# A change to a kernel

A Trainium2 kernel in raw Bass. Each change is traced through the code before it is run; then its result is given, and at the end why.

## The inputs

From the reference program:

~~~python
kernel_name = 'mk_xattn_ffn_d1_seqx_r2_b9cb98'
~~~

The reference program's inputs, by name, type and shape:

~~~text
x: float32 [16, 512, 512]
ctx_1024: float32 [16, 120, 512]
L0_xattn_Wq: float32 [512, 512]
L0_xattn_Wk: float32 [512, 512]
L0_xattn_Wv: float32 [512, 512]
L0_xattn_Wo: float32 [512, 512]
L0_ffn_w_gate: float32 [1536, 512]
L0_ffn_w_up: float32 [1536, 512]
L0_ffn_w_down: float32 [512, 1536]
~~~

## The kernel

This version passes the check below. Parts that the changes do not touch are left out, as marked.

~~~python
import numpy as np
import concourse.bass as bass
from concourse import mybir
from contextlib import ExitStack
FP32 = mybir.dt.float32
FP16 = mybir.dt.float16
I16 = mybir.dt.int16
I32 = mybir.dt.int32
ALU = mybir.AluOpType
ACT = mybir.ActivationFunctionType
AX = mybir.AxisListType
B, S, D, NH, SK, F = 16, 512, 512, 16, 120, 1536
NO = F // 128
NU = 4 * B
NC = 3 * B
QMAX = 32767.0
QS = 4.0
MS = 64.0
SM_SCALE = 1.0 / (float(np.sqrt(32.0)) * QS * QS)
TOP = 16384.0
# ... lines 21 to 27 stand in the diff
NW, ND, NJ = 36, 12, 36
NCONST = 8
def kv_at(s):
    first = sum(n for t, n in KV_STEPS.items() if t < s)
    return range(first, first + KV_STEPS.get(s, 0))
def rotations():
    out = []
    for s in range(-1, NU):
        if s >= 0:
            out.append(("q", s))
        out += [("k", i) for i in kv_at(s) if i % 8 < 4]
    return out
ROTS = rotations()
# ... lines 41 to 49 stand in the diff
    with stack:
        def sem(name):
            return stack.enter_context(nc.semaphore(name))
        def sems(name, n):
            return [sem(f"{name}{i}") for i in range(n)]
        def sbuf(st, name, shape, dt=FP32):
            return st.enter_context(nc.sbuf_tensor(name, shape, dt))
        def sbufs(st, name, n, shape, dt=FP32):
            return [sbuf(st, f"{name}{i}", shape, dt) for i in range(n)]
        PB = stack.enter_context(nc.psum_tensor("banks", [128, 8, 512], FP32))
        bank = [PB[:, i, :] for i in range(8)]
        BQ_, BO_, BP_, BS_ = bank[4], bank[5], bank[6], bank[7]
        id32 = sbuf(stack, "id32", [128, 128])
        amx = sbuf(stack, "amx", [128, 64])
        mv2 = sbuf(stack, "mv2", [128, 64, 2])
        rs2 = sbuf(stack, "rs2", [128, 64])
# ... lines 66 to 70 left out
        XC = sbuf(stack, "XC", [128, 2, 4, 512], FP16)
        XD = sbufs(stack, "XD", 2, [128, 2, 4, 512], FP16)
        WT0 = W0[:].rearrange("p (t a k o) -> p t a k o", t=NO, a=2, k=4)
# ... lines 74 to 77 left out
        s_wld = sems("s_wld", 4)
# ... lines 79 to 106 left out
        s_qe = sem("s_qe")
        s_qw = sems("s_qw", 2)
        s_rm1 = sem("s_rm1")
        s_rm2 = sem("s_rm2")
        s_radd = sem("s_radd")
        s_sm = sem("s_sm")
        s_mx = sem("s_mx")
        s_mt = sem("s_mt")
        s_mte = sem("s_mte")
        s_c1 = sem("s_c1")
        s_p = sem("s_p")
        s_pv = sem("s_pv")
        s_sum = sem("s_sum")
        s_a = sem("s_a")
        s_rc = sem("s_rc")
        s_rg = sem("s_rg")
# ... lines 123 to 129 stand in the diff
        s_xr = sems("s_xr", 2)
        s_o = sem("s_o")
        s_x1 = sem("s_x1")
        s_x1d = sems("s_x1d", 2)
        s_st2 = sem("s_st2")
        s_mv2 = sem("s_mv2")
        s_rs2 = sem("s_rs2")
        s_da = sem("s_da")
        s_ld = sems("s_ld", 2)
        s_jld = sems("s_jld", 3)
        s_wv1 = sem("s_wv1")
        s_wv2 = sem("s_wv2")
        s_ds = sem("s_ds")
        s_dap = sem("s_dap")
        s_dun = sem("s_dun")
        s_dt = sem("s_dt")
# ... lines 146 to 150 left out
        s_xl = sems("s_xl", 2)
# ... lines 152 to 155 left out
        s_xb = sems("s_xb", 2)
        s_xo = sems("s_xo", 2)
# ... lines 158 to 161 left out
        s_ob = sems("s_ob", 3)
        s_gr = sem("s_gr")
        s_gl = sems("s_gl", 2)
        s_gq = sem("s_gq")
        s_gqd = sems("s_gqd", 2)
# ... lines 167 to 175 left out
        s_al = sems("s_al2", 3)
        s_bl = sems("s_bl", 3)
# ... lines 178 to 188 left out
        s_dxr = sems("s_dxr", 2)
        s_dy = sem("s_dy")
        s_dyd = sems("s_dyd", 2)
        s_g = sem("s_g")
        s_ga = sem("s_ga")
        st = stack.enter_context(ExitStack())
        WQ = sbuf(st, "WQ", [128, 2, 4, 512], FP16)
        WO = XC
# ... lines 197 to 200 left out
        wpart = (WK, WV, WQ, WO)
# ... lines 202 to 212 left out
        vun = sbuf(st, "vun", [128, 4])
        qsc = sbuf(st, "qsc", [128, 1])
        X, ST = XA[0], XA[1][:].rearrange("p j d -> p (j d)").bitcast(FP16).rearrange("p (a j d) -> p a j d", a=2, j=4)
        XT = [a[:].rearrange("p a j (k t) -> p a j k t", t=128) for a in XD]
        KR = [W0[:, 3840 * g:3840 * g + 3840].bitcast(FP32).rearrange("p (c n) -> p c n", c=4) for g in range(3)]
        KR.append(sbuf(st, "KR3", [128, 4, 4 * SK]))
        V = sbuf(st, "V", [128, B, 512])
        QE, QW = sbufs(st, "QE", 2, [128, 512]), sbufs(st, "QW", 2, [128, 512])
        QR = sbufs(st, "QR", 8, [128, 512])
        MX = sbuf(st, "MX", [128, 4, 4, 32])
        MT = sbuf(st, "MT", [128, 512], FP16)
        P = sbuf(st, "P", [128, 4, 512])
        A = sbuf(st, "A", [128, 6, 512])
        RC = sbuf(st, "RC", [128, 512])
        RG = sbuf(st, "RG", [128, 64])
        RB = sbufs(st, "RB", 2, [128, 512])
        AH = sbufs(st, "AH", 2, [128, 2, 4, 512], FP16)
        XR, X1 = [RX[:, i, :] for i in range(2)], [RX[:, 2 + i, :] for i in range(2)]
        st1, mv1 = sbufs(st, "st1", 2, [128, 4, 6]), sbufs(st, "mv1", 2, [128, 4, 2])
        rs1 = sbufs(st, "rs1", 2, [128, 8])
        st2 = sbuf(st, "st2", [128, 4, 6])
        xmx, xmn = sbuf(st, "xmx", [128, 64]), sbuf(st, "xmn", [128, 64])
        def qe(n):
            return (QE[0], QE[1], QR[6], QR[7])[n] if n < 4 else QE[n % 2]
        f32 = lambda a: a.rearrange("p a k n -> p (a k n)").bitcast(FP32).rearrange("p (k n) -> p k n", k=4)
        WLD = [A[:, 0:4, :], P[:], f32(XD[1][:]), RX[:]]
        CX = f32(AH[0][:])
        CS = AH[1]
# ... lines 241 to 246 stand in the diff
        w_li = RW[:, 1024:1280].bitcast(I16)
        w_hl = RW[:, 1280:1792].bitcast(FP16).rearrange("p (a n) -> p a n", a=2)
        w_sc = [RW[:, 1792:1858], RW[:, 1858:1924]]
        def w_source(k):
            if k < 24:
                return (w_gate, w_up)[k // 12][(k % 12) * 128:(k % 12 + 1) * 128, :]
            r, c = divmod(k - 24, 3)
            return w_down[r * 128:(r + 1) * 128, c * 512:(c + 1) * 512]
        def w_home(k):
            return wt_d[k // 12, k % 12]
        def x1_rows(b):
            return x[b].rearrange("(p j) d -> p j d", j=4)
        def kv_bank(i):
            return 5 if i >= 29 or i % 2 == 0 else 6
        def kv_empty(e, i):
            if i % 8 < 4:
                e.wait_ge(s_qe, ROT["k", i] + 1)
# ... lines 264 to 277 left out
            if g == 1:
                e.wait_ge(s_wlo, 2)
            if g == 2:
                e.wait_ge(s_v, 4)
            e.dma_start_transpose(CT4[g].rearrange("p a j (k t) -> p (a j k) t", t=128),
                                  CS[:].rearrange("p a j d -> p (a j d)")).then_inc(s_ct, 16)
        def sp_x_load(e, b):
            if b:
                e.wait_ge(s_xlo, 2 * b)
            e.dma_start(X[:], x1_rows(b)).then_inc(s_x, 16)
        def sp_x_turn(e, b):
            e.wait_ge(s_xlo, 2 * b + 2)
            if b == 1:
                e.wait_ge(s_wlo, 3)
            if b >= 2:
# ... lines 293 to 305 stand in the diff
            e.wait_ge(s_cx, 16)
            e.dma_start(WLD[0], wk.rearrange("(k p) e -> p k e", p=128)).then_inc(s_wld[0], 16)
            sp_x_load(e, 0)
            e.wait_ge(s_wld[0], 16)
            e.dma_start(WLD[1], wv.rearrange("(k p) e -> p k e", p=128)).then_inc(s_wld[1], 16)
            for a, t in ((ck, cosk), (sk, sink)):
                e.dma_start(a[:], t).then_inc(s_tab, 16)
            e.dma_start(WLD[2], wq.rearrange("(k p) e -> p k e", p=128)).then_inc(s_wld[2], 16)
            for a, t in ((cq, cosq), (sq, sinq)):
                e.dma_start(a[:], t).then_inc(s_tab, 16)
            sp_ctx_turn(e, 0)
            sp_ctx_load(e, 1)
            sp_swap(e, 0, 4 * SK)
            sp_swap(e, 1, 4 * SK)
            sp_x_turn(e, 0)
            sp_x_load(e, 1)
            sp_ctx_turn(e, 1)
            sp_ctx_load(e, 2)
            sp_swap(e, 2, 4 * SK)
# ... lines 325 to 350 stand in the diff
                    if i % 8 < 4:
                        sp_swap(e, ROT["k", i], 4 * SK)
                if s == 0:
                    sp_ctx_turn(e, 2)
                    sp_ctx_load(e, 3)
                if s == 3:
                    sp_ctx_turn(e, 3)
# ... lines 358 to 366 stand in the diff
                    sp_x_load(e, b + 2)
                for k in range(12):
                    if w_step(k) == s:
                        if k == 0:
                            e.wait_ge(s_v, 16)
                        if k >= 2:
                            e.wait_ge(s_wl, k - 1)
                        e.dma_start(w_ld[k % 2], w_source(k)).then_inc(s_ld[k % 2], 16)
# ... lines 375 to 382 stand in the diff
                                          wt_d[0, t].rearrange("o a i -> o (a i)")).then_inc(s_wt0, 16)
                if s == 64:
                    for i in range(2):
                        if i == 0:
                            e.wait_ge(s_xlo, 2 * B)
                        else:
                            e.wait_ge(s_xt, 16 * B)
                        e.wait_ge(s_x1d[0], 32 * (i + 1))
                        e.wait_ge(s_x1d[1], 32 * (i + 1))
                        e.dma_start(XA[i][:], x1_d[i]).then_inc(s_xl[i], 16)
        def pe_amax(e, n):
            if n == 0:
                e.wait_ge(s_id, 16)
            e.wait_ge(s_am, n + 1)
            e.transpose(PB[0:1, AMAX_BANK[n], 0:128], amc[:, n:n + 1], id32[:]).then_inc(s_at, 1)
# ... lines 398 to 402 left out
        def pe_kv(e, i):
            g, r = divmod(i, 8)
            pk = bank[kv_bank(i)]
# ... lines 406 to 422 left out
        def pe_scores(e, u):
            b, c = divmod(u, 4)
            g0, bb = divmod(b, 4)
            if u + 4 < NU:
                e.wait_ge(s_mx, u + 5)
            else:
                e.wait_ge(s_mx, NU)
                e.wait_ge(s_p, u)
            if c == 0:
                e.wait_ge(s_mte, b + 1)
            if u == 0:
                e.wait_ge(s_sel, 2)
            for g in range(4):
                e.matmul(PB[0:SK, g, :], KR[g0][32 * g:32 * g + 32, c, bb * SK:(bb + 1) * SK], QR[u % 8][32 * g:32 * g + 32, :],
# ... lines 437 to 439 left out
            t.then_inc(s_c1, 1)
        def pe_queries(e, u):
            b, c = divmod(u, 4)
            if u % 4 == 3 and u >= 7:
                e.wait_ge(s_mte, (u - 3) // 4)
            elif u:
                e.wait_ge(s_qe, ROT["q", u - 1] + 1)
# ... lines 447 to 457 left out
        def pe_largest(e, u):
            b, c = divmod(u, 4)
            g0, bb = divmod(b, 4)
            e.wait_ge(s_radd, ROT["q", u] + 1)
            e.wait_ge(s_radd, ROT["k", 8 * g0 + c] + 1)
            if u >= 5:
                e.wait_ge(s_p, u - 4)
            elif u:
                e.wait_ge(s_mx, u)
            if u == 0:
                e.wait_ge(s_cu, 12)
            for j in range(4):
                for g in range(4):
                    t = e.matmul(PB[:, g, j * SK:(j + 1) * SK], QR[u % 8][32 * g:32 * g + 32, j * 128:(j + 1) * 128],
                                 KR[g0][32 * g:32 * g + 32, c, bb * SK:(bb + 1) * SK], start=True, stop=True)
            t.then_inc(s_sm, 1)
        def pe_turn_largest(e, b):
            e.wait_ge(s_qe, ROT["q", min(NU - 1, 4 * b + 6)] + 1)
            e.wait_ge(s_mx, 4 * b + 4)
            for j in range(4):
                t = e.transpose(BQ_[:, j * 128:(j + 1) * 128], MX[:, j, :, :].rearrange("p g r -> p (g r)"), id32[:])
# ... lines 479 to 485 stand in the diff
                e.wait_ge(s_vu, 3)
            if j == 0:
                e.wait_ge(s_alo, 4 * b + 4)
# ... lines 489 to 495 stand in the diff
        def pe_values(e, u):
            b, c = divmod(u, 4)
            e.wait_ge(s_p, u + 1)
            if u:
                e.wait_ge(s_a, u)
            else:
                kv_empty(e, 27)
            if c == 0:
                e.wait_ge(s_ve, b + 1)
            for g in range(4):
                h = 4 * c + g
                t = e.matmul(BP_[32 * g:32 * g + 32, :], V[0:SK, b, h * 32:h * 32 + 32], P[0:SK, g, :], start=True, stop=True)
            t.then_inc(s_pv, 1)
            if c == 0 and b >= 1:
                e.wait_ge(s_rc, b)
# ... lines 511 to 513 left out
        def pe_attention(e):
# ... lines 515 to 529 left out
            for s in range(NSTEP):
                b, c = divmod(s, 4)
                kv = list(kv_at(s))
                amax = {0: 5, 2: 6, 9: 7, 10: 8}.get(s)
                if 0 <= s - 7 < NU:
                    pe_scores(e, s - 7)
                if s < NU:
                    pe_queries(e, s)
                if amax is not None:
                    if amax == 7:
                        kv_empty(e, 31)
                    pe_amax(e, amax)
                for i in kv[:1]:
                    pe_kv(e, i)
                if 0 <= s - 2 < NU:
                    pe_largest(e, s - 2)
                if amax is not None:
                    pe_amax_all(e, amax)
                if c == 2 and 0 <= b - 1 < B:
# ... lines 549 to 556 stand in the diff
            e.wait_ge(s_wsc, 2 * n + 2)
            if n == 3:
                e.wait_ge(s_k, 16)
            e.activation(wpart[n][:, 0, :, :], WLD[n], ACT.Copy, scale=wsc[:, n, 3:4]).then_inc(s_whi, 1)
        def act_ctx(e, g):
            e.wait_ge(s_cu, 4 * g + 2)
            if g == 0:
                e.wait_ge(s_const, NCONST)
            else:
                e.wait_ge(s_ct, 16 * g)
            e.activation(CS[0:SK, 0, :, :], CX[0:SK], ACT.Copy, scale=cun[0:SK, g, 1:2]).then_inc(s_chi, 1)
        def act_rope_in(e, n):
            if n >= 4:
                before = n - 4 if n < 6 else n - 2
                e.wait_ge(s_rm1, before + 1)
                e.wait_ge(s_qw[n % 2], 32 * (before // 2 + 1))
        def act_kv(e, i):
            g, r = divmod(i, 8)
            if r < 4:
                n = ROT["k", i]
# ... lines 577 to 579 left out
                e.activation(qe(n)[:, 0:4 * SK], bank[kv_bank(i)][:, 0:4 * SK], ACT.Copy, scale=cun[:, g, 2:3]).then_inc(s_qe, 1)
            else:
                e.wait_ge(s_v, 4 * g + r - 3)
                e.wait_ge(s_cu, 4 * g + 4)
                e.activation(V[0:SK, 4 * g + r - 4, :], bank[kv_bank(i)][0:SK, :], ACT.Copy, scale=cun[0:SK, g, 3:4]).then_inc(s_ve, 1)
# ... lines 585 to 595 left out
        def act_attention(e):
# ... lines 597 to 608 left out
            for s in range(NSTEP):
                b, c = divmod(s, 4)
                kv = list(kv_at(s))
                u = s - 7
                if 0 <= u < NU:
                    e.wait_ge(s_c1, u + 1)
# ... lines 615 to 619 left out
                if s < NU:
                    n = ROT["q", s]
# ... lines 622 to 630 left out
                for u in normal_at(s):
                    nb, nc_ = divmod(u, 4)
                    e.wait_ge(s_an, u + 1)
                    if nb >= 2:
                        e.wait_ge(s_o, 4 * (nb - 2) + 4)
                    elif u == 0:
                        e.wait_ge(s_v, 16)
                        e.wait_ge(s_ct, 64)
                    e.activation(AH[nb % 2][:, 0, nc_, :], A[:, u % 6, :], ACT.Copy).then_inc(s_ah, 1)
                if c == 2 and 0 <= b - 1 < B:
                    e.wait_ge(s_mt, b)
                    if b >= 2:
                        e.wait_ge(s_c1, 4 * (b - 2) + 4)
                    e.activation(MT[:], BQ_, ACT.Copy, scale=1.0 / MS).then_inc(s_mte, 1)
# ... lines 645 to 654 left out
                for k in range(12):
                    if w_step(k) + 2 == s:
                        e.wait_ge(s_wx, 2 * k + 2)
                        if k >= 1:
                            e.wait_ge(s_ws, 16 * k)
                        e.activation(w_hl[:, 0, :], w_ld[k % 2], ACT.Copy).then_inc(s_wh, 1)
                u = s - 7
                if 0 <= u < NU:
                    e.wait_ge(s_pv, u + 1)
                    if u >= 6:
                        e.wait_ge(s_alo, u - 5)
                    elif u == 0:
                        e.wait_ge(s_wlo, 1)
                    e.activation(A[:, u % 6, :], BP_, ACT.Copy).then_inc(s_a, 1)
                if c == 2 and 0 <= b - 2 < B:
                    e.wait_ge(s_sum, 4 * (b - 2) + 4)
# ... lines 671 to 676 stand in the diff
        def dve_ctx_max(e, g):
            e.wait_ge(s_cx, 16 * (g + 1))
            if g == 0:
                e.wait_ge(s_const, NCONST)
            n = AMAX.index(f"ctx{g}")
            e.tensor_reduce(amc[0:SK, n:n + 1], CX[0:SK], AX.XY, ALU.max, apply_absolute_value=True).then_inc(s_am, 1)
        def dve_ctx_unit(e, g):
            n = AMAX.index(f"ctx{g}")
            e.wait_ge(s_ab, n + 1)
            e.tensor_scalar(cun[:, g, 0:1], PB[:, AMAX_BANK[n], 128:129], 1.0 / TOP, 1e-30, ALU.mult, ALU.max).then_inc(s_cu, 1)
            e.wait_ge(s_cu, 4 * g + 1)
            e.reciprocal(cun[:, g, 1:2], cun[:, g, 0:1]).then_inc(s_cu, 1)
        def dve_ctx_low(e, g):
            e.wait_ge(s_chi, g + 1)
            e.wait_ge(s_cu, 4 * g + 2)
            e.scalar_tensor_tensor(CS[0:SK, 1, :, :].rearrange("p j d -> p (j d)"), CX[0:SK].rearrange("p j d -> p (j d)"),
# ... lines 693 to 713 left out
        def dve_rope_add(e, n):
            what, i = ROTS[n]
            e.wait_ge(s_rm2, n + 1)
            if what == "q":
                e.tensor_tensor(QR[i % 8][:], QR[i % 8][:], QW[n % 2][:], ALU.add).then_inc(s_radd, 1)
            else:
                g, r = divmod(i, 8)
                e.tensor_tensor(KR[g][:, r, :], KR[g][:, r, :], QW[n % 2][:, 0:4 * SK], ALU.add).then_inc(s_radd, 1)
        def dve_x_stats(e, b):
            e.wait_ge(s_x, 16 * (b + 1))
            if b >= 2:
                e.wait_ge(s_lmv, b - 1)
            for j in range(4):
                e.bn_stats(st1[b % 2][:, j, :], X[:, j, :]).then_inc(s_lst, 1)
            e.wait_ge(s_lst, 4 * b + 4)
            if b >= 2:
                e.wait_ge(s_lnb, b - 1)
            for j in range(4):
                t = e.bn_aggr(mv1[b % 2][:, j, :], st1[b % 2][:, j, :])
            t.then_inc(s_lmv, 1)
        def dve_x_shift(e, b):
            q = rs1[b % 2]
            e.wait_ge(s_lrs, 2 * b + 2)
            e.scalar_tensor_tensor(q[:, 4:8], mv1[b % 2][:, :, 0], -1.0, q[:, 0:4], ALU.mult, ALU.mult).then_inc(s_lnb, 1)
        def dve_x_low(e, b):
            for h in range(2):
# ... lines 740 to 745 stand in the diff
        def dve_w_scale(e, k, ld, s_, n, q):
            e.wait_ge(s_, n)
            if k >= 2:
                e.wait_ge(s_wx, 2 * k - 2)
            e.tensor_reduce(q[:, 0:16], v3(ld), AX.X, ALU.max, apply_absolute_value=True).then_inc(s_wv1, 1)
            e.wait_ge(s_wv1, k + 1)
            e.tensor_scalar(q[:, 16:32], q[:, 0:16], 1.0 / 7.0, 1e-12, ALU.mult, ALU.max).then_inc(s_wv2, 1)
            e.wait_ge(s_wv2, 6 * k + 1)
            e.tensor_reduce(q[:, 64:65], q[:, 16:32], AX.X, ALU.max).then_inc(s_wv2, 1)
            e.wait_ge(s_wv2, 6 * k + 2)
            e.tensor_scalar(uns[:, k:k + 1], q[:, 64:65], 1.0 / WTOP, None, ALU.mult).then_inc(s_wv2, 1)
            e.wait_ge(s_wv2, 6 * k + 3)
            e.reciprocal(q[:, 65:66], uns[:, k:k + 1]).then_inc(s_wv2, 1)
            e.wait_ge(s_wv2, 6 * k + 4)
            e.tensor_scalar(q[:, 48:64], q[:, 16:32], q[:, 65:66], None, ALU.mult).then_inc(s_wv2, 1)
            e.reciprocal(q[:, 32:48], q[:, 16:32]).then_inc(s_wv2, 1)
# ... lines 762 to 768 left out
        def dve_attention(e):
# ... lines 770 to 772 left out
            e.tensor_scalar(selM[:], m4[:].unsqueeze(2).to_broadcast([128, 4, SK]), -MS, None, ALU.mult).then_inc(s_sel, 1)
# ... lines 774 to 793 left out
            dve_w_max(e, 2)
            dve_ctx_low(e, 1)
            dve_amax(e, 4)
            dve_w_unit_of(e, 2)
            e.wait_ge(s_wsc, 5)
            e.tensor_scalar(qsc[:], wsc[:, 2, 2:3], 1.0 / XS, None, ALU.mult).then_inc(s_qsc, 1)
            dve_rope_add(e, 0)
            dve_rope_add(e, 1)
            dve_w_low(e, 2)
            dve_rope_add(e, 2)
            dve_ctx_max(e, 2)
            dve_amax(e, 5)
            dve_ctx_unit(e, 2)
            dve_kv_units(e, 2)
            dve_x_stats(e, 1)
# ... lines 809 to 823 stand in the diff
                    dve_rope_add(e, ROT["q", s - 1])
                    for i in kv_at(s - 1):
# ... lines 826 to 836 stand in the diff
                        e.wait_ge(s_mv2, ob)
# ... lines 838 to 848 stand in the diff
                if 0 <= u < NU:
                    mb, mc = divmod(u, 4)
                    e.wait_ge(s_sm, u + 1)
                    if u == 0:
                        e.wait_ge(s_const, NCONST)
                    if mc == 0 and mb:
                        e.wait_ge(s_mt, mb)
                    e.tensor_reduce(MX[:, :, :, mc].rearrange("p j g -> p g j"),
                                    PB[:, 0:4, 0:4 * SK].rearrange("p g (j s) -> p g j s", j=4), AX.X, ALU.max).then_inc(s_mx, 1)
                if s == 0:
                    dve_ctx_low(e, 2)
                if s == 1:
                    dve_ctx_max(e, 3)
                if s == 2:
                    dve_ctx_unit(e, 3)
                    dve_kv_units(e, 3)
# ... lines 865 to 871 left out
                    dve_v_max(e, 3)
                    e.wait_ge(s_vmx, 4)
                    e.tensor_reduce(amc[:, 8:9], vmx[:], AX.X, ALU.max).then_inc(s_am, 1)
                if s == 10:
                    e.wait_ge(s_ab, 9)
                    e.tensor_scalar(vun[:, 0:1], PB[:, AMAX_BANK[8], 128:129], 1.0 / TOP, 1e-30, ALU.mult, ALU.max).then_inc(s_vu, 1)
                    e.wait_ge(s_vu, 1)
                    e.reciprocal(vun[:, 1:2], vun[:, 0:1]).then_inc(s_vu, 1)
                    e.wait_ge(s_wsc, 7)
                    e.tensor_scalar(vun[:, 2:3], vun[:, 0:1], wsc[:, 3, 2:3], None, ALU.mult).then_inc(s_vu, 1)
                    dve_w_low(e, 3)
                if c == 3 and 0 <= b - 2 < B:
                    e.wait_ge(s_rl, 16 * (b - 1))
                    if b == 2:
                        e.wait_ge(s_vu, 2)
# ... lines 887 to 892 stand in the diff
                    dve_x_low(e, b + 1)
                if c == 3 and 2 <= b + 2 < B:
                    dve_x_stats(e, b + 2)
                for k in range(12):
                    if w_step(k) + 1 == s:
                        q = w_sc[k % 2]
                        dve_w_scale(e, k, w_ld[k % 2], s_ld[k % 2], 16 * (k // 2 + 1), q)
                        dve_w_levels(e, k, w_ld[k % 2], w_li, q[:, 32:48], q[:, 48:64])
                if s in (68, 69):
                    dve_normal(e, s - 68)
            e.wait_ge(s_rs2, 2 * B)
            e.tensor_tensor(xmx[:], xmx[:], mv2[:, :, 0], ALU.subtract).then_inc(s_da, 1)
            e.tensor_tensor(xmn[:], mv2[:, :, 0], xmn[:], ALU.subtract).then_inc(s_da, 1)
            e.wait_ge(s_da, 2)
            e.tensor_tensor(xmx[:], xmx[:], xmn[:], ALU.max).then_inc(s_da, 1)
# ... lines 908 to 915 left out
            e.wait_ge(s_x1d[0], 16 * (NU // 2))
            e.wait_ge(s_x1d[1], 16 * (NU // 2))
            e.tensor_scalar(uns[:, 0:12], uns[:, 0:12], gm[:, 0:1], None, ALU.mult).then_inc(s_g, 1)
        def pool_rope_cosine(e, n):
            what, i = ROTS[n]
            if what == "q":
                v, to, cc = (lambda a: a[:]), QR[i % 8][:], cq[:]
            else:
                v = lambda a: a[:, 0:4 * SK].rearrange("p (b s) -> p b s", b=4)
                to = KR[i // 8][:, i % 8, :].rearrange("p (b s) -> p b s", b=4)
                cc = ck[:].unsqueeze(1).to_broadcast([128, 4, SK])
# ... lines 927 to 929 left out
            if what == "q" and i >= 8:
                e.wait_ge(s_c1, i - 7)
            e.tensor_tensor(to, v(qe(n)), cc, ALU.mult).then_inc(s_rm1, 1)
        def pool_rope_sine(e, n):
            what, i = ROTS[n]
            if what == "q":
                v, ss = (lambda a: a[:]), sq[:]
            else:
                v, ss = (lambda a: a[:, 0:4 * SK].rearrange("p (b s) -> p b s", b=4)), sk[:].unsqueeze(1).to_broadcast([128, 4, SK])
            e.wait_ge(s_qw[n % 2], 32 * (n // 2 + 1))
            e.tensor_tensor(v(QW[n % 2]), v(QW[n % 2]), ss, ALU.mult).then_inc(s_rm2, 1)
        def pool_deviation(e, b):
# ... lines 942 to 945 left out
            e.tensor_scalar(q[:, 0:4], mv1[b % 2][:, :, 1], 1e-5, 1.0, ALU.add, ALU.mult).then_inc(s_lrs, 1)
            e.wait_ge(s_lrs, 2 * b + 1)
            e.tensor_tensor(q[:, 0:4], q[:, 0:4], mh[:], ALU.pow).then_inc(s_lrs, 1)
        def pool_attention(e):
# ... lines 950 to 957 left out
            e.wait_ge(s_const, 7)
            e.memset(AH[1][96:128].rearrange("p a j d -> p (a j d)").bitcast(FP32), 0.0).then_inc(s_const, 1)
            e.wait_ge(s_const, NCONST)
            pool_deviation(e, 0)
            pool_rope_cosine(e, 0)
            pool_rope_sine(e, 0)
            pool_rope_cosine(e, 1)
            pool_rope_sine(e, 1)
            pool_rope_cosine(e, 2)
            pool_rope_sine(e, 2)
            pool_deviation(e, 1)
            pool_rope_cosine(e, 3)
            pool_rope_sine(e, 3)
            for s in range(NSTEP):
                b, c = divmod(s, 4)
# ... lines 973 to 992 stand in the diff
                    e.wait_ge(s_rs2, 2 * ob + 1)
                    e.tensor_tensor(q, q, mh[:], ALU.pow).then_inc(s_rs2, 1)
                for k in range(12):
                    if w_step(k) + 2 == s:
                        e.wait_ge(s_wh, k + 1)
                        e.tensor_tensor(w_hl[:, 1, :], w_ld[k % 2], w_hl[:, 0, :], ALU.subtract).then_inc(s_wl, 1)
            e.wait_ge(s_g, 1)
            e.partition_all_reduce(gm[:, 15:16], gm[:, 14:15], 128, bass.bass_isa.ReduceOp.max).then_inc(s_ga, 1)
        def dve_normal(e, i):
            e.wait_ge(s_xl[i % 2], 16 * (i // 2 + 1))
            e.wait_ge(s_rs2, 2 * i + 2)
            for j in range(4):
                e.tensor_scalar(XA[i % 2][:, j, :], XA[i % 2][:, j, :], mv2[:, 4 * i + j, 0:1], rs2[:, 4 * i + j:4 * i + j + 1],
                                ALU.subtract, ALU.mult).then_inc(s_qn, 1)
        st.close()
# ... lines 1008 to 1011 left out
        st = stack.enter_context(ExitStack())
        WT = [WT0, sbuf(st, "WT1", [128, NO, 2, 4, 128], FP16)]
        XI = XD[0][:, 0, :, :].bitcast(I16)
        XB = sbufs(st, "XB", 2, [128, 2, 4, 4, 128], FP16)
        OB = sbufs(st, "OB", 3, [128, 4, 512])
# ... lines 1017 to 1057 left out
        def sp_gate(e):
# ... lines 1059 to 1062 left out
            for i in range(B):
                if i + 1 < B:
                    sp_levels(e, i + 1)
                if i + 2 < B:
                    e.wait_ge(s_qi, i + 1)
                    e.dma_start(XA[i % 2][:], x1_d[i + 2]).then_inc(s_xl[i % 2], 16)
                for m in range(3 * i, 3 * i + 3):
# ... lines 1070 to 1073 left out
                    if 16 <= m < 16 + NO:
# ... lines 1075 to 1080 left out
        def pe_product(e, w, i, ot):
            k = 12 * B * w + NO * i + ot
            pk = bank[k % 8]
            if ot == 0:
                e.wait_ge(s_xb[i % 2], 16 * (8 * w + i // 2 + 1))
                if i == 0:
                    e.wait_ge((s_wt0, s_wt1)[w], 16 * NO)
            if k >= 8:
                e.wait_ge(s_ev, k - 7)
            for kk in range(4):
                for wa, xa in THREE:
                    t = e.matmul(pk[:].rearrange("p (j t) -> p j t", j=4), WT[w][:, ot, wa, kk, :], XB[i % 2][:, xa, :, kk, :],
                                 start=(kk == 0 and wa == 0 and xa == 0), stop=(kk == 3 and wa == 1))
            t.then_inc(s_mm, 1)
        def pe_gate(e):
            for i in range(B):
                for ot in range(NO):
                    pe_product(e, 0, i, ot)
        def act_evict(e, w, i, ot):
            k = 12 * B * w + NO * i + ot
            n, r = divmod(k, 4)
# ... lines 1102 to 1109 left out
            e.activation(OB[n % 3][:, r, :], bank[k % 8][:], ACT.Copy, scale=uns[:, 12 * w + ot:12 * w + ot + 1]).then_inc(s_ev, 1)
        def act_gate(e):
            e.wait_ge(s_g, 4)
            for i in range(B):
                for ot in range(NO):
# ... lines 1115 to 1135 left out
        def dve_job(e, t):
# ... lines 1137 to 1142 left out
            elif k is None:
# ... lines 1144 to 1183 left out
        def pool_gate(e):
# ... lines 1185 to 1191 left out
            for t in range(NJ):
# ... lines 1193 to 1196 left out
                elif m == ND - 1:
# ... lines 1198 to 1217 left out
        def sp_up(e):
# ... lines 1219 to 1221 left out
            for i in range(B):
                for ot in range(NO):
# ... lines 1224 to 1226 left out
                    if ot == 1 and i == 0:
                        e.wait_ge(s_mm, 12 * B)
                        for t in range(NO):
# ... lines 1230 to 1248 left out
        def pe_up(e):
            for i in range(B):
                for ot in range(NO):
# ... lines 1252 to 1266 left out
        def act_up(e):
            for i in range(B):
                for ot in range(NO):
# ... lines 1270 to 1272 left out
                    elif m and ot % 4 == 0 and m + 1 < NC:
# ... lines 1274 to 1283 left out
        def dve_up(e):
            for i in range(B):
                for ot in range(NO):
# ... lines 1287 to 1289 left out
                    elif m and r == 2 and m + 1 < NC:
                        dve_gated(e, m + 1)
                    n = NC + m
                    ob = OB[n % 3]
                    if r == 3 and m < NC - 1:
                        e.wait_ge(s_ev, 4 * n + 4)
                        e.tensor_reduce(amu[:, m:m + 1], flat(ob[:]), AX.X, ALU.max, apply_absolute_value=True).then_inc(s_ur, 1)
                        e.wait_ge(s_pr, m + 1)
                        e.tensor_reduce(amf[:, 4 * m:4 * m + 4], PR[:], AX.X, ALU.max, apply_absolute_value=True).then_inc(s_prm, 1)
                    if m == NC - 1:
                        e.wait_ge(s_ev, 4 * n + r + 1)
                        e.tensor_reduce(amu[:, m + r:m + r + 1], ob[:, r, :], AX.X, ALU.max, apply_absolute_value=True).then_inc(s_ur, 1)
                        e.wait_ge(s_gs, NC)
                        e.wait_ge(s_prm, m)
                        e.tensor_tensor(PR[:, r, :], GS[m % 2][:, r * 512:(r + 1) * 512], ob[:, r, :], ALU.mult).then_inc(s_prd, 1)
# ... lines 1305 to 1336 left out
        st = stack.enter_context(ExitStack())
# ... lines 1338 to 1342 left out
        OH = sbufs(st, "OH", 2, [128, 2, NO, 512], FP16)
# ... lines 1344 to 1357 left out
        def one_sp(e):
            rb, rk = e.alloc_register("rb"), e.alloc_register("rk")
            e.reg_load(rb, mi[0:1, 1:2])
            e.reg_load(rk, mi[0:1, 2:3])
            vb = e.snap(rb, min_val=0, max_val=15)
# ... lines 1363 to 1395 left out
        def looks(e, name, look, sem_, inc_, m, n):
# ... lines 1397 to 1400 left out
            with e.If_ne(r[3], 0):
                if n == 1:
                    look(e, m)
                else:
                    for k in range(4):
                        looks(e, name, look, sem_, inc_, m + k * (n // 4), n // 4)
            with e.Else():
                e.sem_inc(sem_, inc_ * n)
        def choose(e, name, one, look, sem_, inc_):
            with e.If_eq(regs[name][4], 1):
                one(e)
            with e.Else():
# ... lines 1413 to 1415 left out
                for m in range(0, NC, 16):
                    looks(e, name, look, sem_, inc_, m, 16)
        def sp_down(e):
# ... lines 1419 to 1422 left out
            for i in range(B):
                if i >= 2:
                    e.wait_ge(s_dy, 4 * (i - 2) + 4)
                elif i == 1:
                    e.wait_ge(s_lv, 5 * NC)
                e.dma_start(XRd[i % 2][:], x1_d[i]).then_inc(s_dxr[i % 2], 16)
# ... lines 1429 to 1434 left out
        def pe_rows(e, i, j, c):
            k = 4 * i + j
            pk = bank[k % 8]
# ... lines 1438 to 1440 left out
            for a, wa in ((0, 0), (1, 0), (0, 1)):
                for o4 in range(4):
                    ot = 4 * c + o4
                    t = e.matmul(pk[:].rearrange("p (r n) -> p r n", r=4), OH[i % 2][:, a, ot, j * 128:(j + 1) * 128],
                                 WD[:, :, c, wa, o4, :], start=(ot == 0 and a == 0 and wa == 0),
                                 stop=(c == 2 and wa == 1 and o4 == 3))
            if c == 2:
                t.then_inc(s_dmm, 1)
        def pe_down(e):
            e.wait_ge(s_wtd, 16 * NO)
# ... lines 1451 to 1471 left out
        def act_high(e, m):
            i, c = divmod(m, 3)
# ... lines 1474 to 1476 left out
            elif m == 0:
# ... lines 1478 to 1501 left out
        def dve_product(e, m):
            i, c = divmod(m, 3)
# ... lines 1504 to 1514 left out
        def dve_out(e, i, j):
# ... lines 1516 to 1520 left out
            e.scalar_tensor_tensor(Y[i % 2][:, j, :], bank[k % 8][:], gm[:, 11:12], XRd[i % 2][:, j, :], ALU.mult, ALU.add).then_inc(s_dy, 1)
        def dve_down(e):
# ... lines 1523 to 1535 left out
            e.tensor_reduce(ms[:, 0:3], um[:], AX.X, ALU.add).then_inc(s_cand, 1)
# ... lines 1537 to 1544 left out
            e.tensor_reduce(ms[:, 3:6], uc[:, 1, :].rearrange("p (a b) -> p a b", a=3), AX.X, ALU.add).then_inc(s_cand, 1)
# ... lines 1546 to 1578 left out
        def _(e):
# ... lines 1580 to 1584 left out
        def _(e):
# ... lines 1586 to 1590 left out
        def _(e):
# ... lines 1592 to 1596 left out
        def _(e):
# ... lines 1598 to 1602 left out
        def _(e):
# ... lines 1604 to 1624 left out
def kernel(**inputs):
# ... lines 1626 to 1637 left out
    scr = [nc.dram_tensor(n, s, d, kind="Internal").ap() for n, s, d in (
        ("x1_s", (B, 128, 4, 512), FP32), ("g_s", (B, 128, NO * 512), FP32), ("gq_s", (B, 128, NO * 512), I16),
        ("up_s", (B, 128, NO * 512), FP32), ("xt_s", (B, 128, 2, 4, 4, 128), FP16), ("wt_s", (3, NO, 128, 2, 512), FP16),
# ... lines 1641 to 1644 left out
~~~

## The check

Each version is built for the chip and then run in the instruction-level simulator with its race detector on. The run must end, and the outputs must be finite and agree with the reference within bounds. A version can fail by a data race, a semaphore race, a deadlock, NaN or inf, wrong values, a read of memory that it has not written, or a refusal by the build. The simulator fills memory that was never written with NaN and refuses most reads of bytes that still belong to an earlier tile.

## Change 1, to the kernel above

~~~diff
--- before.py
+++ after.py
@@ -21,7 +21,8 @@
 XS = 1024.0
 WTOP = 2340.0
 THREE = ((0, 0), (0, 1), (1, 0))
-NSTEP = NU + 16
+NSTEP = NU + 12
+LATE = NU - 8
 KV_STEPS = {-1: 8, 0: 3, 1: 3, 2: 3, 3: 3, 4: 3, 5: 3, 6: 3, 7: 2, 8: 1}
 AMAX = ("ctx0", "wk", "wv", "ctx1", "wq", "ctx2", "ctx3", "wo", "v")
 AMAX_BANK = (0, 1, 2, 3, 7, 0, 7, 5, 5)
@@ -41,9 +42,21 @@
 ROT = {what: n for n, what in enumerate(ROTS)}
 def normal_at(s):
     b, c = divmod(s - 13, 4)
-    return [4 * b + 2 * c, 4 * b + 2 * c + 1] if 0 <= b < B and c < 2 else []
+    if s == NSTEP - 4:
+        return list(range(NU - 4, NU))
+    return [4 * b + 2 * c, 4 * b + 2 * c + 1] if 0 <= b < B - 1 and c < 2 else []
+def output_at(s):
+    u = s - 15
+    if u < LATE:
+        return [u] if u >= 0 else []
+    u = LATE + 2 * (u - LATE)
+    return [u, u + 1] if u < NU else []
+def deviations_at(s):
+    if s == NSTEP - 1:
+        return [B - 1]
+    return [output_at(s - 2)[-1] // 4] if output_at(s - 2) and (output_at(s - 2)[-1] + 1) % 4 == 0 and s > 15 else []
 def w_step(k):
-    return 15 + 4 * k
+    return 17 + 4 * k
 def build(nc, x, ctxt, wq, wk, wv, wo, w_gate, w_up, w_down, cosq, sinq, cosk, sink, eye, out, scr):
     x1_d, g_d, gq_d, up_d, xt_d, wt_d, sr_d = scr
     stack = ExitStack()
@@ -123,7 +136,7 @@
         s_rl = sem("s_rl")
         s_rr = sem("s_rr")
         s_rd = sem("s_rd")
-        s_rb = sems("s_rb", 2)
+        s_rb = sems("s_rb", 4)
         s_an = sem("s_an")
         s_ah = sem("s_ah")
         s_alo = sem("s_alo")
@@ -241,6 +254,13 @@
         c16 = lambda a: a.rearrange("p k n -> p (k n)").bitcast(FP16).rearrange("p (a j d) -> p a j d", a=2, j=4)
         CT4 = [c16(RX[:]), c16(P[:]), c16(RX[:]), AH[0][:]]
         CT = [a.rearrange("p a j (k t) -> p a j k t", t=128) for a in CT4]
+        def rb(u):
+            if u < NU - 4:
+                return RB[u % 2][:], s_rb[u % 2], 16 * (u // 2 + 1)
+            i = u - NU + 4
+            return QR[i][:], s_rb[i], 16 * ((NU - 4) // 2 + 1) if i < 2 else 16
+        def o_bank(u):
+            return bank[4] if u >= LATE and u % 2 == 0 else bank[5]
         bc = lambda a: a.unsqueeze(2).to_broadcast([128, 16, 32])
         v3 = lambda a: a.rearrange("p (b i) -> p b i", i=32)
         w_ld = [RW[:, 0:512], RW[:, 512:1024]]
@@ -293,13 +313,25 @@
                 e.wait_ge(s_q, 4 * (b - 2) + 4)
             e.dma_start_transpose(XD[b % 2][:].rearrange("p a j (k t) -> p (a j k) t", t=128),
                                   ST.rearrange("p a j d -> p (a j d)")).then_inc(s_xt, 16)
-        def sp_recip(e, u):
+        def dma_recip(e, u):
             b, c = divmod(u, 4)
             e.wait_ge(s_rd, 16 * (b + 1))
-            if u >= 2:
+            if u >= NU - 4:
+                e.wait_ge(s_c1, NU - 4)
+            elif u >= 2:
                 e.wait_ge(s_an, u - 1)
+            to, sem_, _ = rb(u)
+            e.dma_start(to, sr_d[1 + b % 2, 4 * c:4 * c + 4, :].unsqueeze(1).to_broadcast([4, 32, 512])).then_inc(sem_, 16)
+        def dma_sums_out(e, b):
+            e.wait_ge(s_rc, b + 1)
             for g in range(4):
-                e.dma_start(RB[u % 2][32 * g:32 * g + 32, :], sr_d[1 + b % 2, 4 * c + g:4 * c + g + 1, :].to_broadcast([32, 512])).then_inc(s_rb[u % 2], 16)
+                e.dma_start(sr_d[0, g:16:4, :], RC[32 * g:32 * g + 4, :]).then_inc(s_rg, 16)
+        def dma_sums_in(e, b):
+            e.wait_ge(s_rg, 64 * (b + 1))
+            e.dma_start(RG[:], sr_d[0].rearrange("r (e f) -> (r e) f", f=64)).then_inc(s_rl, 16)
+        def dma_recip_out(e, b):
+            e.wait_ge(s_rr, 2 * (b + 1))
+            e.dma_start(sr_d[1 + b % 2].rearrange("r (e f) -> (r e) f", f=64), RG[:]).then_inc(s_rd, 16)
         def sp_attention(e):
             e.dma_start(id32[:], eye).then_inc(s_id, 16)
             sp_ctx_load(e, 0)
@@ -325,26 +357,22 @@
             sp_swap(e, 3, 4 * SK)
             for s in range(NSTEP):
                 b, c = divmod(s, 4)
-                if c == 3 and 0 <= b - 2 < B:
-                    e.wait_ge(s_rc, b - 1)
-                    for g in range(4):
-                        e.dma_start(sr_d[0, g:16:4, :], RC[32 * g:32 * g + 4, :]).then_inc(s_rg, 16)
+                if c == 3 and 0 <= b - 2 < B - 1:
+                    dma_sums_out(e, b - 2)
                 for u in normal_at(s + 1):
-                    sp_recip(e, u)
-                u = s - 14
-                if 0 <= u < NU:
+                    if u < NU - 4:
+                        dma_recip(e, u)
+                for u in output_at(s - 1):
+                    e.wait_ge(s_x1, u + 1)
+                    e.dma_start(x1_d[u // 4, :, u % 4, :], X1[u % 2]).then_inc(s_x1d[u % 2], 16)
+                for u in output_at(s + 1):
                     if u >= 2:
                         e.wait_ge(s_x1, u - 1)
                     else:
                         e.wait_ge(s_wlo, 4)
                     e.dma_start(XR[u % 2], x1_rows(u // 4)[:, u % 4, :]).then_inc(s_xr[u % 2], 16)
-                u = s - 16
-                if 0 <= u < NU:
-                    e.wait_ge(s_x1, u + 1)
-                    e.dma_start(x1_d[u // 4, :, u % 4, :], X1[u % 2]).then_inc(s_x1d[u % 2], 16)
-                if c == 3 and 0 <= b - 2 < B:
-                    e.wait_ge(s_rg, 64 * (b - 1))
-                    e.dma_start(RG[:], sr_d[0].rearrange("r (e f) -> (r e) f", f=64)).then_inc(s_rl, 16)
+                if c == 3 and 0 <= b - 2 < B - 1:
+                    dma_sums_in(e, b - 2)
                 if s < NU:
                     sp_swap(e, ROT["q", s], 512)
                 for i in kv_at(s):
@@ -358,9 +386,8 @@
                 if s == 7:
                     e.wait_ge(s_v, 12)
                     e.dma_start(WLD[3], wo.rearrange("(k p) e -> p k e", p=128)).then_inc(s_wld[3], 16)
-                if c == 3 and 0 <= b - 2 < B:
-                    e.wait_ge(s_rr, 2 * (b - 1))
-                    e.dma_start(sr_d[1 + b % 2].rearrange("r (e f) -> (r e) f", f=64), RG[:]).then_inc(s_rd, 16)
+                if c == 3 and 0 <= b - 2 < B - 1:
+                    dma_recip_out(e, b - 2)
                 if c == 1 and 1 <= b + 1 < B:
                     sp_x_turn(e, b + 1)
                 if c == 2 and 2 <= b + 2 < B:
@@ -375,8 +402,8 @@
                     if w_step(k) + 3 == s:
                         e.wait_ge(s_wl, k + 1)
                         e.dma_start(w_home(k), w_hl).then_inc(s_ws, 16)
-                if 62 <= s < 62 + NO:
-                    t = s - 62
+                if 60 <= s < 60 + NO:
+                    t = s - 60
                     e.wait_ge(s_c1, 48)
                     e.wait_ge(s_ws, 16 * (t + 1))
                     e.dma_start_transpose(WT0[:, t, :, :, :].rearrange("p a k o -> p (a k) o"),
@@ -479,7 +506,11 @@
             t.then_inc(s_mt, 1)
         def pe_output(e, u):
             b, j = divmod(u, 4)
-            if u:
+            if u == LATE:
+                e.wait_ge(s_mte, B)
+            elif u > LATE:
+                e.wait_ge(s_x1, u - 1)
+            elif u:
                 e.wait_ge(s_x1, u)
             else:
                 e.wait_ge(s_wlo, 4)
@@ -489,7 +520,7 @@
             n = 0
             for k in range(4):
                 for wa, a in THREE:
-                    t = e.matmul(BO_, AH[b % 2][:, a, k, j * 128:(j + 1) * 128], WO[:, wa, k, :],
+                    t = e.matmul(o_bank(u), AH[b % 2][:, a, k, j * 128:(j + 1) * 128], WO[:, wa, k, :],
                                  start=(n == 0), stop=(n == 11))
                     n += 1
             t.then_inc(s_o, 1)
@@ -549,8 +580,8 @@
                     pe_turn_largest(e, b - 1)
                 for i in kv[1:]:
                     pe_kv(e, i)
-                if 0 <= s - 15 < NU:
-                    pe_output(e, s - 15)
+                for u in output_at(s):
+                    pe_output(e, u)
                 if 0 <= s - 7 < NU:
                     pe_values(e, s - 7)
         def act_split(e, n):
@@ -671,6 +702,12 @@
                     if b >= 3:
                         e.wait_ge(s_rg, 64 * (b - 2))
                     e.activation(RC[:], BS_, ACT.Copy).then_inc(s_rc, 1)
+                    if b - 2 == B - 1:
+                        dma_sums_out(e, B - 1)
+                        dma_sums_in(e, B - 1)
+                        dma_recip_out(e, B - 1)
+                        for u in range(NU - 4, NU):
+                            dma_recip(e, u)
         def dve_amax(e, n):
             e.wait_ge(s_at, n + 1)
             e.tensor_reduce(amr[0:1, n:n + 1], PB[0:1, AMAX_BANK[n], 0:128], AX.X, ALU.max).then_inc(s_ar, 1)
@@ -740,6 +777,11 @@
                 e.wait_ge(s_xhi, 2 * b + h + 1)
                 e.scalar_tensor_tensor(ST[:, 1, 2 * h:2 * h + 2, :], X[:, 2 * h:2 * h + 2, :], XS, ST[:, 0, 2 * h:2 * h + 2, :],
                                        ALU.mult, ALU.subtract).then_inc(s_xlo, 1)
+        def dve_x1_aggregate(e, b):
+            e.wait_ge(s_st2, 12 * b + 10)
+            for i in range(4):
+                t = e.bn_aggr(mv2[:, 4 * b + i, :], st2[:, i, :])
+            t.then_inc(s_mv2, 1)
         def dve_v_max(e, g):
             e.wait_ge(s_ve, 4 * g + 4)
             e.tensor_reduce(vmx[0:SK, g:g + 1], V[0:SK, 4 * g:4 * g + 4, :], AX.XY, ALU.max, apply_absolute_value=True).then_inc(s_vmx, 1)
@@ -809,15 +851,13 @@
             dve_rope_add(e, 3)
             for s in range(NSTEP):
                 b, c = divmod(s, 4)
-                u = s - 16
-                if 0 <= u < NU:
-                    ob, j = divmod(u, 4)
+                for u in output_at(s - 1):
                     e.wait_ge(s_o, u + 1)
                     e.wait_ge(s_xr[u % 2], 16 * (u // 2 + 1))
                     if u >= 2:
                         e.wait_ge(s_x1d[u % 2], 16 * (u // 2))
                         e.wait_ge(s_st2, 3 * (u - 2) + 3)
-                    e.scalar_tensor_tensor(X1[u % 2], BO_, vun[:, 2:3], XR[u % 2], ALU.mult, ALU.add).then_inc(s_x1, 1)
+                    e.scalar_tensor_tensor(X1[u % 2], o_bank(u), vun[:, 2:3], XR[u % 2], ALU.mult, ALU.add).then_inc(s_x1, 1)
                 if s == 0:
                     dve_x_shift(e, 1)
                 elif s <= NU:
@@ -826,11 +866,12 @@
                         if i % 8 < 4:
                             dve_rope_add(e, ROT["k", i])
                 for u in normal_at(s):
-                    e.wait_ge(s_rb[u % 2], 64 * (u // 2 + 1))
-                    e.wait_ge(s_a, u + 1)
-                    e.tensor_tensor(A[:, u % 6, :], A[:, u % 6, :], RB[u % 2][:], ALU.mult).then_inc(s_an, 1)
-                u = s - 16
-                if 0 <= u < NU:
+                    if u >= NU - 4:
+                        to, sem_, n = rb(u)
+                        e.wait_ge(sem_, n)
+                        e.wait_ge(s_a, u + 1)
+                        e.tensor_tensor(A[:, u % 6, :], A[:, u % 6, :], to, ALU.mult).then_inc(s_an, 1)
+                for u in output_at(s - 1):
                     ob, j = divmod(u, 4)
                     e.wait_ge(s_x1, u + 1)
                     if j == 0 and ob:
@@ -838,11 +879,8 @@
                     e.bn_stats(st2[:, j, :], X1[u % 2]).then_inc(s_st2, 1)
                     e.tensor_reduce(xmx[:, u:u + 1], X1[u % 2], AX.X, ALU.max).then_inc(s_st2, 1)
                     e.tensor_reduce(xmn[:, u:u + 1], X1[u % 2], AX.X, ALU.min).then_inc(s_st2, 1)
-                    if j == 3:
-                        e.wait_ge(s_st2, 3 * u + 1)
-                        for i in range(4):
-                            t = e.bn_aggr(mv2[:, 4 * ob + i, :], st2[:, i, :])
-                        t.then_inc(s_mv2, 1)
+                    if u >= NU - 1:
+                        dve_x1_aggregate(e, ob)
                 if s in (2, 9, 10):
                     dve_amax(e, {2: 6, 9: 7, 10: 8}[s])
                 u = s - 2
@@ -887,6 +925,8 @@
                     e.reciprocal(RG[:], RG[:]).then_inc(s_rr, 1)
                     e.wait_ge(s_rr, 2 * (b - 2) + 1)
                     e.tensor_scalar(RG[:], RG[:], vun[:, 1:2], None, ALU.mult).then_inc(s_rr, 1)
+                if s >= 16 and output_at(s - 2) and (output_at(s - 2)[-1] + 1) % 4 == 0 and output_at(s - 2)[-1] < NU - 1:
+                    dve_x1_aggregate(e, output_at(s - 2)[-1] // 4)
                 if c == 0 and 2 <= b + 1 < B:
                     dve_x_shift(e, b + 1)
                 if c == 1 and 1 <= b + 1 < B:
@@ -973,20 +1013,24 @@
                 if s < NU:
                     pool_rope_cosine(e, ROT["q", s])
                 for u in normal_at(s):
+                    if u < NU - 4:
+                        to, sem_, n = rb(u)
+                        e.wait_ge(sem_, n)
+                        e.wait_ge(s_a, u + 1)
+                        e.tensor_tensor(A[:, u % 6, :], A[:, u % 6, :], to, ALU.mult).then_inc(s_an, 1)
+                if s < NU:
+                    pool_rope_sine(e, ROT["q", s])
+                for u in normal_at(s):
                     nb, nc_ = divmod(u, 4)
                     e.wait_ge(s_ah, u + 1)
                     e.tensor_tensor(AH[nb % 2][:, 1, nc_, :], A[:, u % 6, :], AH[nb % 2][:, 0, nc_, :], ALU.subtract).then_inc(s_alo, 1)
-                if s < NU:
-                    pool_rope_sine(e, ROT["q", s])
                 for i in kv_at(s):
                     if i % 8 < 4:
                         pool_rope_cosine(e, ROT["k", i])
                         pool_rope_sine(e, ROT["k", i])
                 if c == 3 and 2 <= b + 2 < B:
                     pool_deviation(e, b + 2)
-                u = s - 19
-                if c == 3 and 0 <= u < NU:
-                    ob = u // 4
+                for ob in deviations_at(s):
                     q = rs2[:, 4 * ob:4 * ob + 4]
                     e.wait_ge(s_mv2, ob + 1)
                     e.tensor_scalar(q, mv2[:, 4 * ob:4 * ob + 4, 1], 1e-5, 1.0, ALU.add, ALU.mult).then_inc(s_rs2, 1)
~~~

### Trace

1. Hunks in order.
 - NSTEP goes from 80 to 76, and LATE = 56.
 - normal_at, output_at, deviations_at and w_step (15 to 17) set the schedule.
 - s_rb grows from 2 to 4 semaphores. rb(u) picks RB or QR, and o_bank(u) picks bank 4 or 5.
 - sp_recip becomes dma_recip: one DMA with a broadcast source, so the count goes from 64 to 16 per use. The RC/RG/sr_d transfers become dma_* helpers.
 - SP: the X1 store now precedes the XR load. Batch 15 of the sums leaves SP. The wt transposes start at 60.
 - PE: pe_output has new waits and o_bank, and runs over output_at(s).
 - ACT: it issues batch 15's sum and reciprocal DMAs at step 70.
 - DVE: dve_x1_aggregate is new. The x1 loop runs over output_at(s-1), the multiply stays only for u >= 60, the inline bn_aggr is removed, and the aggregate is called late in the step.
 - Pool: it multiplies for u < 60, before the sine; the low half follows the sine; deviations_at drives rs2.

2. Schedule values. output_at(15) = [0] and output_at(70) = [55]. Then 71 gives [56, 57], 72 gives [58, 59], 73 gives [60, 61], 74 gives [62, 63], and 75 gives []. normal_at(69) = [56, 57], normal_at(70) = [58, 59], normal_at(72) = 60..63. The DVE loop over output_at(s-1) reaches u = 63 at s = 75, the last step. All 64 units are covered once.

3. w_step. k = 11 loads at 61 and stores at 64. The wt transpose t runs at step 60+t and waits for `s_ws` at 16*(t+1). Store t is issued at 20+4t, at most 64 for t = 11, against transpose step 71; store 10 at 60 precedes transpose 10 at 70. The order on SP is sound.

4. dma_recip. The destination is [128, 512]. The source is [4, 32, 512] with the middle dim repeated, so partition 32g+r gets row 4c+g, the same values as the four old DMAs. The slowest dims are 128 and 4, so four engines carry data; the Trainium skill's DMA page says the sequencer writes the remaining 16 - k itself, so a full count of 16 still means landed. The count `16 * (u // 2 + 1)` matches one DMA per use. Whether the builder accepts two shapes of equal size is not shown by any printed line.

5. s_rb and s_an with two producers. Even u < 60 give 30 DMAs on s_rb[0], that is 480; u = 60 from ACT makes 496, and rb(60) waits for 16*30+16 = 496. Could ACT's DMA overlap SP's for u = 58? ACT at step 70 first passes `e.wait_ge(s_an, u + 1)` with u = 59, so Pool has already waited for those DMAs. DVE's s_an increments for 60..63 wait on ACT's DMAs, hence come after Pool's 60th. Ordered.

6. QR as target for u >= 60. dma_recip waits `s_c1` >= 60, so scores 0..59 are done. QR[0..3] last served u = 56..59; the live slots for 60..63 are QR[4..7]. The target slots are free.

7. Batch 15 on ACT. At step 70, after RC, ACT waits s_rg 1024, then s_rr 32. s_rr 32 comes from DVE at s = 71 (c = 3, b-2 = 15), which needs s_rl 256 from ACT's own dma_sums_in, already issued. DVE's step 71 before that needs s_o 56, from PE at step 70. No cycle on these lines.

8. Banks in pe_output. u = 56 writes bank 4 after `s_mte` >= 16, ACT's last read of BQ_. u = 57 writes bank 5 after s_x1 >= 56, so x1(55) has been read. u = 58 waits s_x1 >= 57, the read of bank 4 for 56. Each bank's reader finishes first.

9. Pool multiply. SP's dma_recip for 4b+2 waits s_an 4b+1, given by Pool in the same step before the sine that needs SP's swap. Moving the sine after the multiply keeps that from closing a loop.

10. Aggregate on DVE. The removed block ran bn_aggr in the step of j == 3, right after u = 4b+3's statistics. Its only replacement for u < 63 is `if s >= 16 and output_at(s - 2) and ... % 4 == 0 ...: dve_x1_aggregate(...)`. By hand, u = 3 sits in output_at(18), so its statistics run at s = 19, and aggregate 0 is traced at s = 20.

11. Which unit do the statistics treat at s = 20? output_at(19) = [4], so ob = 1, j = 0. The kept lines are `if j == 0 and ob:` and `e.wait_ge(s_mv2, ob)`, a wait for s_mv2 >= 1. Which instruction raises s_mv2? The printed one is `t.then_inc(s_mv2, 1)` in dve_x1_aggregate; batch 0's call is the first. Where does it stand within step 20? The statistics loop is near the top; the aggregate call stands after the RG reciprocal block, below the amax, MX and vun blocks. Both belong to the same DVE stream.

12. Can DVE pass the wait some other way? The Trainium skill describes VectorE's queue as strict FIFO, so the later bn_aggr cannot overtake a wait ahead of it. Before s = 20 no call qualifies: output_at(17) = [2] gives 3 % 4, and output_at(14) = [] at s = 16. The `u >= NU - 1` call comes only at s = 75. s_mv2 remains 0 while DVE waits for 1, so DVE stops at unit 4's statistics.

13. Spread. DVE stalled holds back s_mx for later units and s_x1 for unit 5 onward, so PE, ACT, SP and Pool stop too; Pool's deviations_at(20) = [0] also waits s_mv2 >= 1. The same order would recur at 24, 28 and so on, and at 74 for batch 14 against u = 60.

14. Ranking. The self-wait on DVE at step 20 is certain on every schedule. The broadcast DMA shape is an unproved build question, and no race was found before step 20. The forecast is a deadlock: DVE waits for s_mv2 >= 1, which only its own later instruction can raise.

Verdict before the run: it deadlocks (chance of passing: 3 in 100).

### Result

The version deadlocked.

~~~text
DeadlockException: Deadlock detected!
simulate(): machine quiescent with 55 timeline(s) still parked — deadlock:
  core 0 I-11660: parked on SemWait { wait: SyncWait { sync_type: semaphore, id: 170, ant_name: Some("s_mv2"), wait_mode: sem_ge_imm, wait_value: Some(1), wait_reg: None }, receive_overhead_ns: 35 }
  core 0 I-14049: parked on SemWait { wait: SyncWait { sync_type: semaphore, id: 143, ant_name: Some("s_mx"), wait_mode: sem_ge_imm, wait_value: Some(19), wait_reg: None }, receive_overhead_ns: 29 }
~~~

## Trying a fix

Step 11 of the trace found it. The first printed park, `s_mv2` at 1, asks for the value that DVE's wait for unit 4 at s = 20 needs. The second, `s_mx` at 19, is PE's `u + 5` for u = 14 at s = 21; DVE would raise it for unit 18 later in its step 20. The other 53 timelines are not printed.

~~~diff
--- before.py
+++ after.py
@@ -926,6 +926,6 @@
                     e.wait_ge(s_rr, 2 * (b - 2) + 1)
                     e.tensor_scalar(RG[:], RG[:], vun[:, 1:2], None, ALU.mult).then_inc(s_rr, 1)
-                if s >= 16 and output_at(s - 2) and (output_at(s - 2)[-1] + 1) % 4 == 0 and output_at(s - 2)[-1] < NU - 1:
-                    dve_x1_aggregate(e, output_at(s - 2)[-1] // 4)
+                if s >= 16 and output_at(s - 1) and (output_at(s - 1)[-1] + 1) % 4 == 0 and output_at(s - 1)[-1] < NU - 1:
+                    dve_x1_aggregate(e, output_at(s - 1)[-1] // 4)
                 if c == 0 and 2 <= b + 1 < B:
                     dve_x_shift(e, b + 1)
~~~

Batch b is now aggregated late in the step that computed its last statistics: s = 19 for batch 0, 71 for 13, 73 for 14. The next batch's first statistics come one step later, so `s_mv2` is already raised. The wait for 12 * b + 10 counts only earlier DVE work, and Pool's deviations still follow. The run built and simulated the broadcast DMA. Left are the untested tail, where ACT issues batch 15's DMAs, and buffer reuse in left-out later phases. Chance of passing: 82 in 100.

The patched version passed the check.

The run confirms that an aggregate late in the step of its last statistics frees `st2` in time, and that the tail and batch 15's transfers on ACT run to the end; the patched version was not run on a chip. The patch cures the fault. It gives up the one-step delay of the aggregate for batches 0 to 14. For the first park the message names no engine: Pool's `e.wait_ge(s_mv2, ob + 1)` for ob = 0 asks for the same value.

## Why change 1 failed

The rule comes from the code: a stream must not wait for a count that cannot be reached without an increment that stands later in that same stream. In the kernel before the change, the inline `bn_aggr` under `if j == 3` stood right after the fourth unit's statistics, one step ahead of the wait that guards `st2`.

A chip would hang too (not run): the Trainium skill states that VectorE's queue is strict FIFO.

The trace in hindsight. The forecast was right, and steps 10 to 12 decided it. Recounted: the units of `output_at`, 496 for `s_rb`, 1024, 32 and 256 for batch 15's transfers, and the recurrence at 24, 28 and 74 all agree with the code. Step 4 left open whether the builder takes the broadcast shape; the result settles that, since this version built and ran, and the patched version, which keeps that DMA, passed. Step 11 rests on the printed increment of `s_mv2`, with some DVE lines left out; the parked wait at 1 fits it.

To carry over. When an instruction that raises a semaphore is moved later within one in-order engine stream, check that each wait in that same stream that needs its increment still stands after it, beginning with the first; here that wait guards the next write of a single buffer.
